# A change to a kernel

A Trainium2 kernel in raw Bass. Each change is traced through the code before it is run; then its result is given, and at the end why.

## The inputs

From the reference program:

~~~python
kernel_name = 'mk_gps_d2_gnn_r16_7c32ef'
~~~

The reference program's inputs, by name, type and shape:

~~~text
x: float32 [6250, 256]
src: int32 [100000]
dst: int32 [100000]
edge_weight: float32 [100000]
L0_gnn_weight: float32 [256, 256]
L0_gnn_bias: float32 [256]
L0_mix_Wq: float32 [256, 256]
L0_mix_bq: float32 [256]
L0_mix_Wk: float32 [256, 256]
L0_mix_bk: float32 [256]
L0_mix_Wv: float32 [256, 256]
L0_mix_bv: float32 [256]
L0_mix_Wo: float32 [256, 256]
L0_mix_bo: float32 [256]
L0_mix_W1: float32 [256, 1024]
L0_mix_b1: float32 [1024]
L0_mix_W2: float32 [1024, 256]
L0_mix_b2: float32 [256]
L0_mix_ln1_g: float32 [256]
L0_mix_ln1_b: float32 [256]
L0_mix_ln2_g: float32 [256]
L0_mix_ln2_b: float32 [256]
L0_ffn_gamma: float32 [256]
L0_ffn_beta: float32 [256]
L0_ffn_Wr: float32 [256, 8]
L0_ffn_br: float32 [8]
L0_ffn_W1: float32 [8, 256, 512]
L0_ffn_b1: float32 [8, 512]
L0_ffn_W2: float32 [8, 512, 256]
L0_ffn_b2: float32 [8, 256]
L1_gnn_W: float32 [256, 256]
L1_gnn_att_src: float32 [4, 64]
L1_gnn_att_dst: float32 [4, 64]
L1_gnn_bias: float32 [256]
L1_mix_w_qkv: float32 [768, 256, 5]
L1_mix_bn_gamma: float32 [768]
L1_mix_bn_beta: float32 [768]
L1_mix_w_dw: float32 [768, 1, 5]
L1_mix_w_pw: float32 [768, 32, 1]
L1_mix_w_res: float32 [256, 512, 1]
L1_mix_b_res: float32 [256]
L1_ffn_sW1: float32 [256, 256]
L1_ffn_sb1: float32 [256]
L1_ffn_sW2: float32 [256, 128]
L1_ffn_sb2: float32 [128]
L1_ffn_sW3: float32 [128, 256]
L1_ffn_sb3: float32 [256]
L1_ffn_eW1: float32 [4, 256, 128]
L1_ffn_eb1: float32 [4, 128]
L1_ffn_eW2: float32 [4, 128, 64]
L1_ffn_eb2: float32 [4, 64]
L1_ffn_eW3: float32 [4, 64, 256]
L1_ffn_eb3: float32 [4, 256]
L1_ffn_gW: float32 [256, 4]
L1_ffn_gb: float32 [4]
~~~

## The kernel

This version passes the check below. Parts that the changes do not touch are left out, as marked.

~~~python
import math
from contextlib import ExitStack
import numpy as np
import concourse.bass as bass
from concourse import mybir
F32 = mybir.dt.float32
I32 = mybir.dt.int32
U32 = mybir.dt.uint32
BF16 = mybir.dt.bfloat16
ALU = mybir.AluOpType
ACT = mybir.ActivationFunctionType
AX = mybir.AxisListType
P = 128
N = 6250
D = 256
T = (N + P - 1) // P
# ... lines 17 to 19 left out
STEPS = 18
HALF = STEPS // 2
# ... lines 22 to 24 left out
GROUP = 7
HEADS = 8
FF = 1024
NEXP, HID = 8, 512
CQ = 768
TBL = D + 12
BIG = 1.0e30
EPS = 1e-5
MAXNORM = float(np.float32(1.0 - 1e-5))
ATANH_MAX = math.atanh(MAXNORM)
# ... lines 35 to 53 left out
def newton_rsqrt(dve, out, x, tmp):
    dve.tensor_scalar(out.bitcast(I32), x.bitcast(I32), -0.5, 1597463007.0, ALU.mult, ALU.add)
    dve.drain()
    for _ in range(3):
        if x.shape[-1] == 1:
            dve.scalar_tensor_tensor(tmp, out, x, out, ALU.mult, ALU.mult)
        else:
            dve.tensor_tensor(tmp, out, x, ALU.mult)
            dve.drain()
            dve.tensor_tensor(tmp, tmp, out, ALU.mult)
        dve.drain()
        dve.tensor_scalar(tmp, tmp, -0.5, 1.5, ALU.mult, ALU.add)
        dve.drain()
        dve.tensor_tensor(out, out, tmp, ALU.mult)
        dve.drain()
def normalise(dve, out, x, stats, mv, rs, tmp, wait_for_out=None):
    dve.bn_stats(stats, x)
    dve.drain()
    dve.bn_aggr(mv, stats)
    dve.drain()
    dve.tensor_scalar(mv[:, 1:2], mv[:, 1:2], EPS, None, ALU.add)
    dve.drain()
    newton_rsqrt(dve, rs, mv[:, 1:2], tmp)
    if wait_for_out:
        wait_for_out()
    dve.tensor_scalar(out, x, mv[:, 0:1], rs, ALU.subtract, ALU.mult)
def uses_before(t, b):
    return t * 8 - 8 * b
def over_pairs(eng, step, first=0, count=T):
    with eng.Fori(0, count // 2) as i:
        step(i * 2 + first, 0)
        step(i * 2 + (first + 1), 1)
    if count % 2:
        step(first + count - 1, (count - 1) % 2)
def build_edge_tables(nc, g):
    with ExitStack() as ctx:
        sb = lambda n, s, d=F32: ctx.enter_context(nc.sbuf_tensor(n, s, d))
        sem = lambda n: g.semaphore(nc, ctx, n)
# ... lines 92 to 104 left out
        turned = ctx.enter_context(nc.psum_tensor("et_turned", [P, 5, P], F32))
# ... lines 106 to 108 left out
        stats, mv = sb("et_stats", [P, GROUP, 6]), sb("et_mv", [P, GROUP, 2])
        variance, tmp = sb("et_variance", [P, T]), sb("et_tmp", [P, T])
        GW = STEPS * GROUP
# ... lines 112 to 218 left out
def layer0_projections(nc, g):
    with ExitStack() as ctx:
        sb = lambda n, s, d=F32: ctx.enter_context(nc.sbuf_tensor(n, s, d))
        sem = lambda n: g.semaphore(nc, ctx, n)
        bank = lambda n: ctx.enter_context(nc.psum_tensor(n, [P, 512], F32))
# ... lines 224 to 234 left out
        turned, sum_ps = bank("a_turned"), bank("a_sumps")
# ... lines 236 to 241 left out
        def turns(eng, step):
            step(0, 0)
            with eng.Fori(0, (T - 3) // 2) as i:
                step(i * 2 + 1, 1)
                step(i * 2 + 2, 0)
            step(T - 2, 1)
            step(T - 1, 0)
# ... lines 249 to 260 left out
            def step(t, b):
                sp.wait_ge(s["sup_ready"], t + 3)
                sp.dma_start(g.sup_table[bass.ds(t * P, P), :], sup[:, b, :]).then_inc(sup_stored[b], 16)
# ... lines 264 to 282 left out
            def step(t, b):
                if not among_last(t, 1):
                    act.wait_ge(s["sup_done"], t)
                    copy_turned(t + 1, 1 - b)
                act.wait_ge(s["lin_ready"], t + 1)
                act.activation(k_exp[:, b, :], k_lin[:, b, :], ACT.Exp).then_inc(s["k_exp_ready"], 1)
                act.wait_ge(s["phi_ready"], t + 1)
                act.wait_ge(s["q_done"], t + 1)
                for h in range(2):
                    act.activation(q_exp[:, b, h * P:(h + 1) * P], q_ps[b][:, h * P:(h + 1) * P], ACT.Exp, bias=b_q[:, h:h + 1])
                for h in range(2):
                    last = act.activation(q_pos[:, b, h * P:(h + 1) * P], q_ps[b][:, h * P:(h + 1) * P], ACT.Relu, bias=b_q[:, h:h + 1])
                last.then_inc(s["q_ready"], 1)
                act.wait_ge(s["sup_done"], t + 1)
                act.wait_ge(sup_stored[b], uses_before(t, b))
                act.copy(sup[:, b, :], sup_ps[b][:, 0:D]).then_inc(s["sup_ready"], 1)
# ... lines 299 to 355 left out
            def turn(t, b):
                pe.wait_ge(s["xn_ready"], t + 1)
                pe.wait_ge(s["xt_ready"], t)
                for h in range(2):
                    last = pe.transpose(turned[:, h * P:(h + 1) * P], xn[:, b, h * P:(h + 1) * P], g.ident[:, :])
                last.then_inc(s["x_turned"], 1)
# ... lines 362 to 390 left out
def layer0_edges_of_any_order(nc, g):
    with ExitStack() as ctx:
        sb = lambda n, s, d=F32: ctx.enter_context(nc.sbuf_tensor(n, s, d))
        sem = lambda n: g.semaphore(nc, ctx, n)
# ... lines 395 to 397 left out
        messages, spread = sb("ga_messages", [P, D]), sb("ga_spread", [P, P])
# ... lines 399 to 401 left out
        spread_ready, product_done, edges_used, stored = sem("ga_spread_ready"), sem("ga_product_done"), sem("ga_edges_used"), sem("ga_stored")
# ... lines 403 to 427 left out
        def _(dve):
            general = dve.value_load(g.general[0:1, 0:1], min_val=0, max_val=1)
            with dve.If(general > 0):
                dve.wait_ge(base_made, 1)
                dve.wait_ge(x_in, 16)
                with dve.Fori(0, EC) as c:
# ... lines 434 to 438 left out
                    with dve.Fori(0, T) as t:
                        at = bass.ds(t, 1)
# ... lines 441 to 456 left out
def layer1_edges_of_any_order(nc, g):
    with ExitStack() as ctx:
        sb = lambda n, s, d=F32: ctx.enter_context(nc.sbuf_tensor(n, s, d))
        sem = lambda n: g.semaphore(nc, ctx, n)
        rows = sb("gb_rows", [P, T, TBL])
        source, target, target_f = sb("gb_source", [P, 1], I32), sb("gb_target", [P, P], I32), sb("gb_targetf", [P, P])
        messages, ones, node_id = sb("gb_messages", [P, TBL]), sb("gb_ones", [P, P]), sb("gb_nodeid", [P, T])
        diagonal, scores = sb("gb_diagonal", [P, 4, P]), sb("gb_scores", [P, 4, P])
        penalty, alpha, turned = sb("gb_penalty", [P, P]), sb("gb_alpha", [P, 4, P]), sb("gb_turned", [P, 4, P])
        top, decay, part = sb("gb_top", [P, 4]), sb("gb_decay", [P, 4]), sb("gb_part", [P, 4])
        scores_ps, turned_ps, product = (ctx.enter_context(nc.psum_tensor("gb_ps" + n, [P, 512], F32)) for n in "abc")
# ... lines 468 to 508 left out
        def _(dve):
            general = dve.value_load(g.general[0:1, 0:1], min_val=0, max_val=1)
            with dve.If(general > 0):
                dve.wait_ge(s["constants"], 1)
                dve.wait_ge(s["rows_in"], 16)
                with dve.Fori(0, EC) as c:
# ... lines 515 to 523 left out
                    with dve.Fori(0, T) as t:
                        at = bass.ds(t, 1)
# ... lines 526 to 573 left out
def layer0_graph_and_attention(nc, g):
    with ExitStack() as ctx:
        sb = lambda n, s, d=F32: ctx.enter_context(nc.sbuf_tensor(n, s, d))
        sem = lambda n: g.semaphore(nc, ctx, n)
        bank = lambda n: ctx.enter_context(nc.psum_tensor(n, [P, 512], F32))
# ... lines 579 to 581 left out
        messages = sb("b_messages", [P, 2, STEPS, D])
        sources = sb("b_sources", [P, 2, STEPS], I32)
        spread = sb("b_spread", [P, 2, HALF, P])
# ... lines 585 to 591 left out
        stats, mv, rs, tmp = sb("b_stats", [P, 6]), sb("b_mv", [P, 2]), sb("b_rs", [P, 1]), sb("b_tmp", [P, 1])
        agg_ps, attn_ps, out_ps, turned_ps, down_ps = (bank("b_" + n) for n in ("agg", "attn", "outp", "turn", "down"))
# ... lines 594 to 601 left out
        def turns(eng, step, last):
            step(0, 0, True)
            with eng.Fori(0, PAIRS) as i:
                step(i * 2 + 1, 1, False)
                step(i * 2 + 2, 0, False)
            last(T - 1, 0)
# ... lines 608 to 617 left out
            def step(t, b):
                sp.wait_ge(s["x_free"], t + 1)
                sp.dma_start(x_in[:, b, :], g.x_plus[bass.ds(t * P, P), :]).then_inc(x_loaded[b], 16)
# ... lines 621 to 623 left out
            def step(t, b):
                pool.wait_ge(s["messages_free"], t + 1)
                pool.tensor_copy(sources[:, b, :], g.e_src[:, bass.ds(t * STEPS, STEPS)]).then_inc(s["sources_ready"], 1)
                pool.wait_ge(s["sources_ready"], t + 1)
                pool.sem_inc(s["gathers_begun"], 1)
                for j in range(STEPS):
                    pool.indirect_dma_start(messages[:, b, j, :], None, g.sup_table[:, :],
                                            bass.IndirectOffsetOnAxis(ap=sources[:, b, j:j + 1], axis=0)).then_inc(messages_in[b], 16)
# ... lines 632 to 638 left out
            def step(t, b, first):
                copy_sums(t, b)
                act.wait_ge(s["turned_done"], t + 1)
                act.copy(h1_t[:, :, :], turned_ps[:, 0:D].rearrange("p (c n) -> p c n", c=2)).then_inc(s["h1t_ready"], 1)
                for u in range(2):
                    act.wait_ge(s["up_done"], t * 2 + u + 1)
                    for c in range(4):
                        chunk = act.activation(hidden[:, u * 4 + c, :], up_ps[u][:, c * P:(c + 1) * P], ACT.Relu, bias=b_1[:, u * 4 + c:u * 4 + c + 1])
                    chunk.then_inc(s["hidden_ready"], 1)
# ... lines 648 to 663 left out
                dve.tensor_tensor(ratio[:, :, :], attn_ps[:, 0:D].rearrange("p (c n) -> p c n", c=2), inverse[:, :, :], ALU.mult).then_inc(s["ratio_ready"], 1)
# ... lines 665 to 695 left out
            def step(t, b, first, final=False):
                attention(t, b)
                if not final:
                    spread_edges(t + 1, 0)
                first_norm(t, b)
                if not final:
                    spread_edges(t + 1, 1)
                if not first:
                    second_norm(t - 1, 1 - b)
# ... lines 705 to 747 left out
                pe.sem_inc(s["messages_free"], 1)
# ... lines 749 to 766 left out
def layer0_experts(nc, g):
    with ExitStack() as ctx:
        sb = lambda n, s, d=F32: ctx.enter_context(nc.sbuf_tensor(n, s, d))
        sem = lambda n: g.semaphore(nc, ctx, n)
        bank = lambda n: ctx.enter_context(nc.psum_tensor(n, [P, 512], F32))
# ... lines 772 to 785 left out
        second = sb("d_second", [P, NEXP])
        weight_t = sb("d_weightt", [NEXP, P])
        stats, mv, rs, tmp = sb("d_stats", [P, 6]), sb("d_mv", [P, 2]), sb("d_rs", [P, 1]), sb("d_tmp", [P, 1])
# ... lines 789 to 812 left out
        def _(act):
# ... lines 814 to 816 left out
            def exponent(t, b):
# ... lines 818 to 822 left out
            def step(t, b, final):
                for e in range(NEXP):
                    act.wait_ge(s["up_done"], t * NEXP + e + 1)
                    for c in range(HC):
                        last = act.activation(hidden[:, e % 2, c, :], up_ps[e % 2][:, c * P:(c + 1) * P], ACT.Gelu,
                                              bias=b_1[:, e * HC + c:e * HC + c + 1])
                    last.then_inc(s["hidden_ready"], 1)
                    if not final and e == 4:
                        copy_turned(t + 1, 1 - b)
                    if not final and e == 5:
                        exponent(t + 1, 1 - b)
                    if not final and e == 7:
                        copy_weights(t + 1, 1 - b)
# ... lines 836 to 841 left out
        def _(dve):
            def rows(t):
                return g.xn[:, bass.ds(t, 1), :].rearrange("p a n -> p (a n)")
# ... lines 845 to 860 left out
                dve.tensor_tensor(gap[:, :], top[:, 1:2], top[:, 0:1], ALU.subtract).then_inc(s["gap_ready"], 1)
# ... lines 862 to 875 left out
                dve.tensor_tensor(weight[:, b, :], weight[:, b, :], second[:, :], ALU.add).then_inc(s["weight_ready"], 1)
# ... lines 877 to 902 left out
        def _(pe):
            def turn(t, b):
                pe.wait_ge(s["xe_ready"], t + 1)
                for c in range(2):
                    last = pe.transpose(turned_ps[:, c * P:(c + 1) * P], xe[:, b, c * P:(c + 1) * P], g.ident[:, :])
                last.then_inc(s["turned_done"], 1)
# ... lines 909 to 932 left out
            def step(t, b, final):
                for e in range(NEXP):
                    up(t, b, e)
                    if not final:
                        if e == 4:
                            turn(t + 1, 1 - b)
                        if e == 5:
                            route(t + 1, 1 - b)
                        if e == 7:
                            turn_weights(t + 1, 1 - b)
                    if e:
                        down(t, b, e - 1)
                if not final:
                    biases(t + 1, 1 - b)
                down(t, b, NEXP - 1)
# ... lines 948 to 951 left out
def layer1_projections(nc, g):
    with ExitStack() as ctx:
        sb = lambda n, s, d=F32: ctx.enter_context(nc.sbuf_tensor(n, s, d))
        sem = lambda n: g.semaphore(nc, ctx, n)
        bank = lambda n: ctx.enter_context(nc.psum_tensor(n, [P, 512], F32))
# ... lines 957 to 961 left out
        stats, mv_one, mv = sb("c_stats", [P, 6]), sb("c_mvone", [P, 2]), sb("c_mv", [P, T, 2])
        mean, var, rstd, rstd_log = (sb("c_" + n, [P, T]) for n in ("mean", "var", "rstd", "rstdlog"))
        norm2, inv, clipped, sq, series, log_up, log_down, tmp, small = (sb("c_s" + str(i), [P, T]) for i in range(9))
# ... lines 965 to 983 left out
            def step(t, b):
                sp.wait_ge(s["table_ready"], t + 1)
                sp.dma_start(g.att_table[bass.ds(t * P, P), :], table[:, b, :]).then_inc(table_out[b], 16)
                sp.wait_ge(s["conv_ready"], t + 1)
                sp.dma_start(g.conv[bass.ds(t, 1), :, :].rearrange("a (c p) n -> p (a c) n", p=P), conv[:, b, :, :]).then_inc(conv_out[b], 16)
# ... lines 989 to 1003 left out
            def step(t, b):
                act.wait_ge(s["turned_done"], t + 1)
                act.copy(pair_t[:, b, :, :], turned_ps[:, :].rearrange("p (c n) -> p c n", c=4)).then_inc(s["pairt_ready"], 1)
                act.wait_ge(s["projected"], t + 1)
                act.wait_ge(s["dst_taken"], t + 1)
                act.copy(table[:, b, 0:D + 4], att_ps[:, 0:D + 4]).then_inc(s["table_ready"], 1)
                act.wait_ge(conv_out[b], uses_before(t, b))
                act.wait_ge(s["stats_taken"], t)
                act.copy(conv[:, b, 0:4, :], conv_ps0[:, :].rearrange("p (c n) -> p c n", c=4))
                act.copy(conv[:, b, 4:6, :], conv_ps1[:, 0:2 * P].rearrange("p (c n) -> p c n", c=2)).then_inc(s["conv_ready"], 1)
            over_pairs(act, step)
        @block.vector
        def _(dve):
# ... lines 1017 to 1075 left out
            def rows(t, b):
                dve.wait_ge(s["turned_done"], t)
                x2 = g.xn[:, bass.ds(t, 1), :].rearrange("p a n -> p (a n)")
                at = bass.ds(t, 1)
                dve.tensor_scalar(pair[:, b, 0, :], x2, mean[:, at], rstd[:, at], ALU.subtract, ALU.mult)
                dve.tensor_scalar(pair[:, b, 1, :], x2, mean[:, at], rstd_log[:, at], ALU.subtract, ALU.mult).then_inc(s["pair_ready"], 1)
            def step(t, b, final=False):
                if not final:
                    rows(t + 1, 1 - b)
                dve.wait_ge(s["projected"], t + 1)
                dve.tensor_copy(own_score[:, :, :].rearrange("p k h -> p (k h)"), att_ps[:, D:D + 8])
                dve.tensor_copy(g.a_dst[:, bass.ds(t, 1), :].rearrange("p a n -> p (a n)"), att_ps[:, D + 4:D + 8])
                dve.drain()
                dve.wait_ge(table_out[b], uses_before(t, b))
                own = table[:, b, D + 4:D + 8]
                dve.tensor_tensor(own, own_score[:, 0, :], own_score[:, 1, :], ALU.add)
                dve.drain()
                dve.scalar_tensor_tensor(own, own, 0.2, own, ALU.mult, ALU.max).then_inc(s["dst_taken"], 1)
                dve.wait_ge(s["conv_ready"], t + 1)
                for c in range(6):
                    last = dve.bn_stats(g.conv_stats[:, c, bass.ds(t, 1), :].rearrange("p a n -> p (a n)"), conv[:, b, c, :])
                last.then_inc(s["stats_taken"], 1)
# ... lines 1098 to 1133 left out
def layer1_outputs(nc, g):
    with ExitStack() as ctx:
        sb = lambda n, s, d=F32: ctx.enter_context(nc.sbuf_tensor(n, s, d))
        sem = lambda n: g.semaphore(nc, ctx, n)
        bank = lambda n, d=F32: ctx.enter_context(nc.psum_tensor(n, [P, 2048 // (4 if d == F32 else 2)], d))
        S4 = STEPS * 4
        sources = sb("e_sources", [P, 2, STEPS], I32)
        messages = sb("e_messages", [P, 2, STEPS, TBL])
        own = sb("e_own", [P, 2, TBL])
        spread, spread_h, spread_t = sb("e_spread", [P, STEPS, P]), sb("e_spreadh", [P, STEPS, P], BF16), sb("e_spreadt", [P, STEPS, P], BF16)
        ident_h = sb("e_identh", [P, P], BF16)
        score, first = sb("e_score", [P, STEPS, 4]), sb("e_first4", [P, STEPS, 4])
        rows_t, run = sb("e_rowst", [S4, 2 * P]), sb("e_run", [S4, P])
        run_last, rest = sb("e_runlast", [P, STEPS, 4]), sb("e_rest", [P, STEPS, 4])
        run_h = sb("e_runh", [P, STEPS, 13], BF16)
        picked, picked_sum, absent = sb("e_picked", [P, STEPS, 13]), sb("e_pickedsum", [P, STEPS, 4]), sb("e_absent", [P, STEPS, 1])
# ... lines 1150 to 1152 left out
        fetched, fetched_sum = sb("e_fetched", [P, STEPS, 24]), sb("e_fetchedsum", [P, STEPS, 8])
        z = sb("e_z", [P, S4 + 4])
        ex = sb("e_ex", [P, 2, S4 + 4])
        agg, den = sb("e_agg", [P, D]), sb("e_den", [P, 4])
        b_gat = sb("e_bgat", [P, D])
        gat_neg, gat = sb("e_gatneg", [P, D]), sb("e_gat", [P, 2, D])
        conv_in = sb("e_conv", [P, 2, 6, P])
        bn_mv, bn_a, bn_b, bn_t, gamma, beta = sb("e_bnmv", [P, 6, 2]), sb("e_bna", [P, 6]), sb("e_bnb", [P, 6]), sb("e_bnt", [P, 6]), sb("e_gamma", [P, 6]), sb("e_beta", [P, 6])
# ... lines 1161 to 1171 stand in the diff
        x_w1, x_w2, x_w3 = sb("e_xw1", [P, 4, 2, P]), sb("e_xw2", [P, 4, 64]), sb("e_xw3", [64, 4, D])
        s_b1, s_b2, x_b1, x_b2 = sb("e_sb1", [P, 2]), sb("e_sb2", [P, 1]), sb("e_xb1", [P, 4]), sb("e_xb2", [64, 4])
        out_b = sb("e_outb", [5, D])
        g_w, g_b = sb("e_gw", [P, 2, 4]), sb("e_gb", [P, 4])
        hid_s, hid_x, hid_s2, hid_x2 = sb("e_hids", [P, 2, P]), sb("e_hidx", [P, 4, P]), sb("e_hids2", [P, P]), sb("e_hidx2", [64, 4, P])
        gate, gate_e, gate_m, gate_s = sb("e_gate", [P, 8]), sb("e_gatee", [P, 4]), sb("e_gatem", [P, 1]), sb("e_gates", [P, 1])
        top, best, best_f, gap, ratio, share = sb("e_top", [P, 8]), sb("e_best", [P, 8], U32), sb("e_bestf", [P, 8]), sb("e_gap", [P, 1]), sb("e_ratio", [P, 1]), sb("e_share", [P, 2])
        weight, second, weight_t = sb("e_weightx", [P, 5]), sb("e_second", [P, 4]), sb("e_weightt", [5, P])
        result = sb("e_result", [P, 2, D])
        st_ps = [bank("e_st0", BF16), bank("e_st1", BF16)]
        sc_ps, agg_ps, m_ps, f_ps = bank("e_sc"), bank("e_aggps"), [bank("e_m0"), bank("e_m1")], [bank("e_f0"), bank("e_f1")]
        names = ("weights identh sources_ready gathers_begun messages_free own_free spread_ready spreadh_ready scores_ready turned_rows rows_ready "
                 "run_ready run_turned st_done st_copied runh_ready picked_done picked_ready nodeh_ready fetched_done fetched_ready "
# ... lines 1185 to 1191 stand in the diff
        own_in = [sem("e_own_in0"), sem("e_own_in1")]
        conv_loaded = [sem("e_conv_in0"), sem("e_conv_in1")]
# ... lines 1194 to 1196 left out
        def one_turn(order, chains, t, b, on):
            G, X, F = chains
            parts = {"G": G(t + 1, 1 - b) if on[0] else {}, "X": X(t, b) if on[1] else {}, "F": F(t - 1, 1 - b) if on[2] else {}}
            for name in order:
                chain, part = name.split(".")
                if part in parts[chain]:
                    parts[chain][part]()
        def turns(eng, turn):
            turn(-1, 1, True, False, False)
            turn(0, 0, True, True, False)
            with eng.Fori(0, PAIRS - 1) as i:
                turn(i * 2 + 1, 1, True, True, True)
                turn(i * 2 + 2, 0, True, True, True)
            turn(T - 2, 1, True, True, True)
            turn(T - 1, 0, False, True, True)
            turn(T, 1, False, False, True)
        @block.sync
        def _(sp):
# ... lines 1215 to 1234 left out
            for r in range(4):
                part = slice(32 * r, 32 * r + 32)
# ... lines 1237 to 1259 left out
            sp.wait_ge(result_out[1], 16 * (T // 2))
        @block.gpsimd
# ... lines 1262 to 1277 stand in the diff
                def halves():
                    act.wait_ge(s["agg_done"], t)
                    act.wait_ge(s["spread_ready"], t + 1)
                    act.copy(spread_h[:, :, :], spread[:, :, :]).then_inc(s["spreadh_ready"], 1)
# ... lines 1282 to 1284 left out
                def turned():
# ... lines 1286 to 1288 left out
                def picks():
                    act.wait_ge(s["picked_done"], t + 1)
                    act.copy(picked[:, :, :], sc_ps[:, 0:STEPS * 13].rearrange("p (j n) -> p j n", j=STEPS)).then_inc(s["picked_ready"], 1)
                def fetches():
                    act.wait_ge(s["fetched_done"], t + 1)
                    act.copy(fetched[:, :, :], sc_ps[:, 0:STEPS * 24].rearrange("p (j n) -> p j n", j=STEPS)).then_inc(s["fetched_ready"], 1)
                def exps():
                    act.wait_ge(s["z_ready"], t + 1)
                    act.activation(ex[:, b, :], z[:, :], ACT.Exp).then_inc(s["ex_ready"], 1)
                def elu():
                    act.wait_ge(s["gat_neg"], t + 1)
                    act.activation(gat_neg[:, :], gat_neg[:, :], ACT.Exp).then_inc(s["gat_exp"], 1)
                return {"halves": halves, "rows": rows_, "turned": turned, "picks": picks, "fetches": fetches, "exps": exps, "elu": elu}
            def X(t, b):
                def relu():
# ... lines 1304 to 1307 left out
                def copies():
                    flat = cat[:, :, :].rearrange("p a n -> p (a n)")
                    act.wait_ge(s["mixed_ready"], t)
                    for r in range(2):
                        act.wait_ge(s["m_done"], t * 2 + r + 1)
                        act.copy(flat[:, r * 384:r * 384 + 384], m_ps[0][:, 0:384])
                        act.copy(flat[:, CQ + r * 384:CQ + r * 384 + 384], m_ps[1][:, 0:384]).then_inc(s["m_copied"], 1)
                    act.drain()
                    act.activation(squares[:, :], flat, ACT.Square, accum_out=norm2[:, :]).then_inc(s["norm2_ready"], 1)
                def scale():
                    act.wait_ge(s["scale1_ready"], t + 1)
                    act.activation(cat[:, :, 0:64], cat[:, :, 0:64], ACT.Relu, scale=scale1[:, :])
                    act.activation(cat[:, :, 64:96], cat[:, :, 64:96], ACT.Copy, scale=scale1[:, :]).then_inc(s["scaled_cat"], 1)
                def square3():
                    act.wait_ge(s["mixed_ready"], t + 1)
                    act.activation(squares[:, 0:512], mixed[:, :, :].rearrange("p a n -> p (a n)"), ACT.Square, accum_out=norm3[:, :]).then_inc(s["norm3_ready"], 1)
                def turned():
                    act.wait_ge(s["mixed_turned"], t + 1)
                    act.copy(mixed_t[:, :, :], f_ps[0][:, :].rearrange("p (c n) -> p c n", c=4)).then_inc(s["mixedt_ready"], 1)
                def square4():
                    act.drain()
                    act.wait_ge(s["ft_ready"], t + 1)
                    act.activation(squares[:, 0:D], ft[:, :], ACT.Square, accum_out=norm4[:, :]).then_inc(s["norm4_ready"], 1)
                def tanh():
                    act.wait_ge(s["length_ready"], t + 1)
                    act.activation(tanh4[:, :], length4[:, :], ACT.Tanh).then_inc(s["tanh_ready"], 1)
                return {"relu": relu, "copies": copies, "scale": scale, "square3": square3, "turned": turned, "square4": square4, "tanh": tanh}
            def F(t, b):
                def turned():
                    act.wait_ge(s["xf_turned"], t + 1)
                    act.copy(xf_t[:, :, :], f_ps[0][:, 0:D].rearrange("p (c n) -> p c n", c=2)).then_inc(s["xft_ready"], 1)
                def layer_1():
                    act.wait_ge(s["hidden1"], t + 1)
# ... lines 1341 to 1344 left out
                    last.then_inc(s["hidden1_ready"], 1)
                def gates():
                    act.wait_ge(s["gate_max"], t + 1)
                    act.activation(gate_e[:, :], gate[:, 0:4], ACT.Exp, bias=gate_m[:, :], accum_out=gate_s[:, :]).then_inc(s["gate_exp"], 1)
                def layer_2():
                    act.wait_ge(s["hidden2"], t + 1)
# ... lines 1351 to 1353 left out
                    last.then_inc(s["hidden2_ready"], 1)
                def ratios():
                    act.wait_ge(s["gap_ready"], t + 1)
                    act.activation(ratio[:, :], gap[:, :], ACT.Exp).then_inc(s["ratio_ready"], 1)
                def weights():
# ... lines 1359 to 1365 stand in the diff
            def turn(t, b, *on):
                one_turn(ORDER, (G, X, F), t, b, on)
            turns(act, turn)
        @block.vector
        def _(dve):
            def rows(t):
                return g.xn[:, bass.ds(t, 1), :].rearrange("p a n -> p (a n)")
            def heads(x):
                return x.rearrange("p (h n) -> p h n", h=4)
            def wide(x, n):
                return x.unsqueeze(2).broadcast_to([P, x.shape[1], n])
            def G(t, b):
                at = bass.ds(t * STEPS, STEPS)
# ... lines 1379 to 1387 stand in the diff
                def scan():
                    dve.wait_ge(s["rows_ready"], t + 1)
                    dve.tensor_tensor_scan(run[:, :], rows_t[:, P:2 * P], rows_t[:, 0:P], -BIG, ALU.add, ALU.max).then_inc(s["run_ready"], 1)
                def last_of_run():
                    dve.wait_ge(s["run_turned"], t + 1)
                    dve.tensor_tensor(run_last[:, :, :], sc_ps[:, 2 * P:2 * P + S4].rearrange("p (j n) -> p j n", j=STEPS), wide(g.e_last[:, at], 4), ALU.mult)
                    dve.tensor_copy(run_h[:, :, 12:13], wide(g.e_last[:, at], 1))
# ... lines 1395 to 1397 left out
                    dve.sem_inc(s["runh_ready"], 1)
                def node_max():
# ... lines 1400 to 1422 left out
                    dve.sem_inc(s["nodeh_ready"], 1)
                def exponents():
# ... lines 1425 to 1433 left out
                    dve.tensor_tensor(score[:, :, :], score[:, :, :], fetched_sum[:, :, 4:8], ALU.subtract)
                    dve.drain()
                    dve.tensor_scalar(z[:, 0:S4], score[:, :, :].rearrange("p j h -> p (j h)"), 0.0, None, ALU.min).then_inc(s["z_ready"], 1)
                def scale():
                    dve.wait_ge(s["ex_ready"], t + 1)
# ... lines 1439 to 1447 stand in the diff
                    own_ex = ex[:, b, S4:S4 + 4]
                    dve.tensor_tensor(heads(own[:, b, 0:D]), heads(own[:, b, 0:D]), wide(own_ex, 64), ALU.mult)
                    dve.tensor_tensor(own_den[:, :], own[:, b, D + 8:D + 12], own_ex, ALU.mult)
                    dve.drain()
                    dve.tensor_tensor(den[:, :], agg_ps[:, D:D + 4], own_den[:, :], ALU.add)
                    dve.drain()
                    dve.reciprocal(den[:, :], den[:, :])
                    dve.tensor_tensor(agg[:, :], agg_ps[:, 0:D], own[:, b, 0:D], ALU.add)
                    dve.drain()
                    dve.tensor_tensor(heads(agg[:, :]), heads(agg[:, :]), wide(den[:, :], 64), ALU.mult)
                    dve.drain()
                    dve.tensor_tensor(agg[:, :], agg[:, :], b_gat[:, :], ALU.add)
# ... lines 1460 to 1478 stand in the diff
                    dve.wait_ge(s["norm3_ready"], t)
                    q, k, v = cat[:, :, 0:32], cat[:, :, 32:64], cat[:, :, 64:96]
                    dve.tensor_scalar(divisor[:, :, :], v, 1e-15, None, ALU.add)
                    dve.reduce_sum(k_sum[:, :], k, axis=AX.X)
                    dve.drain()
                    dve.reciprocal(divisor[:, :, :], divisor[:, :, :])
                    dve.tensor_tensor(mixed[:, :, :], v, wide(k_sum[:, :], 32), ALU.mult)
                    dve.drain()
# ... lines 1487 to 1526 stand in the diff
                    dve.tensor_scalar(gate_m[:, :], gate_m[:, :], -1.0, None, ALU.mult).then_inc(s["gate_max"], 1)
                def gate_2():
                    dve.wait_ge(s["gate_exp"], t + 1)
                    dve.reciprocal(gate_s[:, :], gate_s[:, :])
                    dve.drain()
                    dve.tensor_scalar(gate[:, 0:4], gate_e[:, :], gate_s[:, :], None, ALU.mult)
                    dve.drain()
                    dve.max(top[:, :], gate[:, :])
                    dve.drain()
                    dve.tensor_tensor(gap[:, :], top[:, 1:2], top[:, 0:1], ALU.subtract).then_inc(s["gap_ready"], 1)
                    dve.max_index(best[:, :], top[:, :], gate[:, :])
                    dve.drain()
                    dve.tensor_copy(best_f[:, :], best[:, :])
                def gate_3():
                    dve.wait_ge(s["ratio_ready"], t + 1)
# ... lines 1542 to 1550 left out
                    dve.tensor_tensor(weight[:, 0:4], weight[:, 0:4], second[:, :], ALU.add).then_inc(s["weight_ready"], 1)
                def outputs():
# ... lines 1553 to 1555 left out
                    dve.tensor_tensor(res, rows(t), f_ps[1][:, 0:D], ALU.add)
                    for e, ps_ in enumerate((f_ps[0], m_ps[0], m_ps[1], f_ps[0])):
                        dve.drain()
                        dve.wait_ge(s["expert_done"], t * 4 + e + 1)
                        last = dve.scalar_tensor_tensor(res, ps_[:, 0:D], weight[:, e:e + 1], res, ALU.mult, ALU.add)
                        if e < 3:
                            last.then_inc(s["expert_used"], 1)
# ... lines 1563 to 1571 stand in the diff
            dve.memset(weight[:, 4:5], 1.0)
            dve.sem_inc(s["messages_free"], 2)
            dve.wait_ge(s["weights"], LOADS)
            for c in range(6):
                dve.bn_aggr(bn_mv[:, c, :], g.conv_stats[:, c, :, :].rearrange("p a n -> p (a n)"))
# ... lines 1577 to 1580 left out
            dve.tensor_scalar(bn_t[:, :], bn_t[:, :], -float(NP) * (NP - N) / float(N) ** 2, EPS, ALU.mult, ALU.add)
# ... lines 1582 to 1594 left out
            dve.sem_inc(s["bn_ready"], 1)
            turns(dve, turn)
        @block.tensor
        def _(pe):
            def G(t, b):
                def scores():
# ... lines 1601 to 1603 left out
                    pe.transpose(sc_ps[0:S4, P:2 * P], first[:, :, :].rearrange("p j h -> p (j h)"), g.ident[:, :]).then_inc(s["turned_rows"], 1)
                def turn_spread():
# ... lines 1606 to 1614 left out
                def turn_run():
                    pe.wait_ge(s["run_ready"], t + 1)
                    pe.transpose(sc_ps[:, 2 * P:2 * P + S4], run[:, :], g.ident[0:S4, 0:S4]).then_inc(s["run_turned"], 1)
                def pick():
# ... lines 1619 to 1622 left out
                def fetch():
# ... lines 1624 to 1628 left out
                def sums():
                    for half in range(2):
                        pe.wait_ge(s["scaled"], t * 2 + half + 1)
                        if half == 0:
                            pe.wait_ge(s["gat_neg"], t)
# ... lines 1634 to 1637 left out
                    pe.sem_inc(s["messages_free"], 1)
                return {"scores": scores, "turn_spread": turn_spread, "turn_run": turn_run, "pick": pick, "fetch": fetch, "sums": sums}
            def X(t, b):
                def lift():
                    pe.wait_ge(s["h_in"], t + 1)
                    for r in range(2):
                        pe.wait_ge(s["m_copied"], t * 2 + r)
# ... lines 1645 to 1650 left out
                    pe.sem_inc(s["lifted"], 1)
# ... lines 1652 to 1662 left out
                return {"lift": lift, "turn_mixed": turn_mixed, "residual": residual}
            def F(t, b):
                def turned():
                    pe.wait_ge(s["xf_ready"], t + 1)
                    pe.wait_ge(s["mixedt_ready"], t + 1)
                    for c in range(2):
                        last = pe.transpose(f_ps[0][:, c * P:(c + 1) * P], xf[:, c * P:(c + 1) * P], g.ident[:, :])
                    last.then_inc(s["xf_turned"], 1)
# ... lines 1671 to 1679 stand in the diff
                    for e in range(4):
                        for c in range(2):
                            last = pe.matmul(f_ps[0][:, e * P:(e + 1) * P], x_w1[:, e, c, :], xf_t[:, c, :], start=c == 0, stop=c == 1)
                    last.then_inc(s["hidden1"], 1)
                def layer_2():
                    pe.wait_ge(s["hidden1_ready"], t + 1)
                    for c in range(2):
                        pe.matmul(f_ps[1][:, 0:P], s_w2[:, c, :], hid_s[:, c, :], start=c == 0, stop=c == 1)
                    for e in range(4):
# ... lines 1689 to 1694 stand in the diff
                    pe.wait_ge(s["hidden2_ready"], t + 1)
                    pe.wait_ge(s["weightt_ready"], t + 1)
                    pe.matmul(f_ps[1][:, 0:D], hid_s2[:, :], s_w3[:, :], start=True, stop=False)
                    pe.matmul(f_ps[1][:, 0:D], weight_t[:, :], out_b[:, :], start=False, stop=True).then_inc(s["shared_done"], 1)
                    for e, ps_ in enumerate((f_ps[0], m_ps[0], m_ps[1], f_ps[0])):
                        if e == 3:
# ... lines 1701 to 1707 stand in the diff
            pe.wait_ge(s["weights"], LOADS)
            turns(pe, turn)
# ... lines 1710 to 1717 left out
def build(nc, g, stages=99):
    with ExitStack() as ctx:
        sb = lambda n, s, d=F32: ctx.enter_context(nc.sbuf_tensor(n, s, d))
        g.ident = sb("ident", [P, P])
        g.node = sb("node", [P, P])
# ... lines 1723 to 1725 left out
        g.e_src = sb("e_src", [P, T * STEPS], I32)
        g.e_dst, g.e_weight, g.e_last, g.e_first = (sb("e_" + n, [P, T * STEPS]) for n in ("dst", "weight", "last", "first"))
# ... lines 1728 to 1784 left out
~~~

## The check

Each version is built for the chip and then run in the instruction-level simulator with its race detector on. The run must end, and the outputs must be finite and agree with the reference within bounds. A version can fail by a data race, a semaphore race, a deadlock, NaN or inf, wrong values, a read of memory that it has not written, or a refusal by the build. The simulator fills memory that was never written with NaN and refuses most reads of bytes that still belong to an earlier tile.

## Change 1, to the kernel above

~~~diff
--- before.py
+++ after.py
@@ -1161,11 +1161,12 @@
         w_dw, w_pw = sb("e_wdw", [P, 6]), sb("e_wpw", [P, 6, P])
         cat = sb("e_cat", [P, 16, 96])
         squares = sb("e_squares", [P, 2 * CQ])
-        norm2, r1, t1, scale1 = sb("e_norm2", [P, 1]), sb("e_r1", [P, 1]), sb("e_t1", [P, 1]), sb("e_scale1", [P, 1])
+        norm2, r1, root_in, exponent, scale1 = (sb("e_" + n, [P, 1]) for n in ("norm2", "r1", "rootin", "exponent", "scale1"))
         k_sum, mixed, divisor = sb("e_ksum", [P, 16]), sb("e_mixed", [P, 16, 32]), sb("e_divisor", [P, 16, 32])
         norm3, scale3 = sb("e_norm3", [P, 1]), sb("e_scale3", [P, 1])
         mixed_t, w_res, b_res = sb("e_mixedt", [P, 4, P]), sb("e_wres", [P, 4, D]), sb("e_bres", [P, D])
         ft, norm4, r4, tanh4, length4 = sb("e_ft", [P, D]), sb("e_norm4", [P, 1]), sb("e_r4", [P, 1]), sb("e_tanh4", [P, 1]), sb("e_length4", [P, 1])
+        radius4 = sb("e_radius4", [P, 1])
         xf, xf_t = sb("e_xf", [P, D]), sb("e_xft", [P, 2, P])
         stats, mv, rs = sb("e_stats", [P, 6]), sb("e_mv", [P, 2]), sb("e_rs", [P, 1])
         s_w1, s_w2, s_w3 = sb("e_sw1", [P, 2, D]), sb("e_sw2", [P, 2, P]), sb("e_sw3", [P, D])
@@ -1185,7 +1186,7 @@
                  "z_ready ex_ready scaled agg_done gat_neg gat_exp "
                  "bn_ready h_in lifted m_done m_copied norm2_ready scale1_ready scaled_cat mixed_ready norm3_ready mixed_turned mixedt_ready res_done "
                  "ft_ready norm4_ready length_ready tanh_ready x3_ready "
-                 "xf_ready xf_turned xft_ready hidden1 hidden1_ready hidden2 hidden2_ready gate_max gate_exp gap_ready ratio_ready weight_ready weight_turned weightt_ready "
+                 "scale3_ready moments_ready rs_ready xf_ready xf_turned xft_ready hidden1 hidden1_ready hidden2 hidden2_ready gate_max gate_exp gap_ready ratio_ready weight_ready weight_turned weightt_ready "
                  "shared_done expert_done expert_used result_ready").split()
         s = {n: sem("e_" + n) for n in names}
         messages_in = [sem("e_messages_in0"), sem("e_messages_in1")]
@@ -1262,16 +1263,54 @@
         def _(pool):
             pool.memset(w_pw[:, :, :], 0.0)
             pool.drain()
+            pool.memset(exponent[:, :], -0.5)
             pool.tensor_copy(ident_h[:, :], g.ident[:, :]).then_inc(s["identh"], 1)
-            def step(t, b):
-                pool.wait_ge(s["messages_free"], t + 1)
-                pool.tensor_copy(sources[:, b, :], g.e_src[:, bass.ds(t * STEPS, STEPS)]).then_inc(s["sources_ready"], 1)
-                pool.wait_ge(s["sources_ready"], t + 1)
-                pool.sem_inc(s["gathers_begun"], 1)
-                for j in range(STEPS):
+            def inverse_root(out, x, low, op):
+                pool.tensor_scalar(root_in[:, :], x, low, None, op)
+                pool.drain()
+                pool.tensor_tensor(out, root_in[:, :], exponent[:, :], ALU.pow)
+                pool.drain()
+            def gather(t, b, part):
+                if part == 0:
+                    pool.wait_ge(s["messages_free"], t + 1)
+                    pool.tensor_copy(sources[:, b, :], g.e_src[:, bass.ds(t * STEPS, STEPS)]).then_inc(s["sources_ready"], 1)
+                    pool.wait_ge(s["sources_ready"], t + 1)
+                    pool.sem_inc(s["gathers_begun"], 1)
+                for j in range(part * STEPS // 3, (part + 1) * STEPS // 3):
                     pool.indirect_dma_start(messages[:, b, j, :], None, g.att_table[:, :],
                                             bass.IndirectOffsetOnAxis(ap=sources[:, b, j:j + 1], axis=0)).then_inc(messages_in[b], 16)
-            over_pairs(pool, step)
+            def X(t, b):
+                def cut(out, norm):
+                    inverse_root(r1[:, :], norm, 1e-30, ALU.max)
+                    return pool.tensor_scalar(out, r1[:, :], ATANH_MAX, 1.0, ALU.mult, ALU.min)
+                def scale_1():
+                    pool.wait_ge(s["norm2_ready"], t + 1)
+                    cut(scale1[:, :], norm2[:, :]).then_inc(s["scale1_ready"], 1)
+                def scale_3():
+                    pool.wait_ge(s["norm3_ready"], t + 1)
+                    pool.wait_ge(s["ft_ready"], t)
+                    cut(scale3[:, :], norm3[:, :]).then_inc(s["scale3_ready"], 1)
+                def length():
+                    pool.wait_ge(s["norm4_ready"], t + 1)
+                    inverse_root(r4[:, :], norm4[:, :], 1e-30, ALU.max)
+                    pool.tensor_tensor(length4[:, :], root_in[:, :], r4[:, :], ALU.mult).then_inc(s["length_ready"], 1)
+                return {"scale_1": scale_1, "scale_3": scale_3, "length": length}
+            def F(t, b):
+                def root():
+                    pool.wait_ge(s["moments_ready"], t + 1)
+                    inverse_root(rs[:, :], mv[:, 1:2], EPS, ALU.add)
+                    pool.sem_inc(s["rs_ready"], 1)
+                return {"root": root}
+            def G(t, b):
+                if isinstance(t, int) and t >= T - 1:
+                    return {}
+                return {"first": lambda: gather(t + 1, 1 - b, 0), "second": lambda: gather(t + 1, 1 - b, 1), "third": lambda: gather(t + 1, 1 - b, 2)}
+            ORDER = "F.root G.first X.scale_1 G.second X.scale_3 G.third X.length".split()
+            def turn(t, b, *on):
+                one_turn(ORDER, (G, X, F), t, b, on)
+            for part in range(3):
+                gather(0, 0, part)
+            turns(pool, turn)
         @block.scalar
         def _(act):
             def G(t, b):
@@ -1359,7 +1398,7 @@
                     act.wait_ge(s["weight_turned"], t + 1)
                     act.copy(weight_t[:, :], m_ps[0][0:5, 0:P]).then_inc(s["weightt_ready"], 1)
                 return {"turned": turned, "layer_1": layer_1, "gates": gates, "layer_2": layer_2, "ratios": ratios, "weights": weights}
-            ORDER = ("G.halves F.turned X.relu G.rows X.copies G.turned F.layer_1 F.gates X.scale G.picks F.layer_2 F.ratios X.square3 "
+            ORDER = ("G.halves G.rows F.turned X.relu X.copies G.turned F.layer_1 F.gates X.scale G.picks F.layer_2 F.ratios X.square3 "
                      "G.fetches F.weights X.turned G.exps X.square4 X.tanh G.elu").split()
             act.wait_ge(s["weights"], LOADS)
             act.wait_ge(s["bn_ready"], 1)
@@ -1379,9 +1418,7 @@
                 def build():
                     dve.wait_ge(s["agg_done"], t)
                     dve.wait_ge(s["spreadh_ready"], t)
-                    for j in range(STEPS):
-                        last = dve.tensor_scalar(spread[:, j, :], g.node[:, :], g.e_dst[:, bass.ds(t * STEPS + j, 1)], None, ALU.is_equal)
-                    last.then_inc(s["spread_ready"], 1)
+                    dve.tensor_tensor(spread[:, :, :], g.node[:, :].unsqueeze(1).broadcast_to([P, STEPS, P]), wide(g.e_dst[:, at], P), ALU.is_equal).then_inc(s["spread_ready"], 1)
                     dve.wait_ge(messages_in[b], uses_before(t, b) * STEPS + 16 * STEPS)
                     dve.tensor_copy(score[:, :, :], messages[:, b, :, D:D + 4])
                     dve.tensor_copy(first[:, :, :], wide(g.e_first[:, at], 4)).then_inc(s["scores_ready"], 1)
@@ -1439,9 +1476,8 @@
                     for half in range(2):
                         part = slice(half * HALF, half * HALF + HALF)
                         e = ex[:, b, half * HALF * 4:(half + 1) * HALF * 4]
-                        for j in range(half * HALF, half * HALF + HALF):
-                            mj = heads(messages[:, b, j, 0:D])
-                            dve.tensor_tensor(mj, mj, wide(ex[:, b, 4 * j:4 * j + 4], 64), ALU.mult)
+                        features = messages[:, b, part, 0:D].rearrange("p j (h n) -> p j h n", h=4)
+                        dve.tensor_tensor(features, features, e.rearrange("p (j h) -> p j h", h=4).unsqueeze(3).broadcast_to([P, HALF, 4, 64]), ALU.mult)
                         dve.tensor_copy(messages[:, b, part, D:D + 4], e.rearrange("p (j h) -> p j h", h=4)).then_inc(s["scaled"], 1)
                 def finish():
                     dve.wait_ge(s["agg_done"], t + 1)
@@ -1460,19 +1496,14 @@
                     dve.drain()
                     dve.tensor_scalar(gat_neg[:, :], agg[:, :], 0.0, None, ALU.min).then_inc(s["gat_neg"], 1)
                     dve.sem_inc(s["own_free"], 1)
+                def elu():
                     dve.wait_ge(s["gat_exp"], t + 1)
                     dve.scalar_tensor_tensor(gat[:, b, :], agg[:, :], 0.0, gat_neg[:, :], ALU.max, ALU.add)
                     dve.drain()
                     dve.tensor_scalar(gat[:, b, :], gat[:, b, :], -1.0, None, ALU.add)
                     dve.drain()
-                return {"build": build, "scan": scan, "last_of_run": last_of_run, "node_max": node_max, "exponents": exponents, "scale": scale, "finish": finish}
+                return {"build": build, "scan": scan, "last_of_run": last_of_run, "node_max": node_max, "exponents": exponents, "scale": scale, "finish": finish, "elu": elu}
             def X(t, b):
-                def scale_1():
-                    dve.wait_ge(s["norm2_ready"], t + 1)
-                    dve.tensor_scalar(norm2[:, :], norm2[:, :], 1e-30, None, ALU.max)
-                    dve.drain()
-                    newton_rsqrt(dve, r1[:, :], norm2[:, :], t1[:, :])
-                    dve.tensor_scalar(scale1[:, :], r1[:, :], ATANH_MAX, 1.0, ALU.mult, ALU.min).then_inc(s["scale1_ready"], 1)
                 def attend():
                     dve.wait_ge(s["scaled_cat"], t + 1)
                     dve.wait_ge(s["mixedt_ready"], t)
@@ -1487,40 +1518,33 @@
                     dve.tensor_tensor(mixed[:, :, :], mixed[:, :, :], q, ALU.mult)
                     dve.drain()
                     dve.tensor_tensor(mixed[:, :, :], mixed[:, :, :], divisor[:, :, :], ALU.mult).then_inc(s["mixed_ready"], 1)
-                def scale_3():
-                    dve.wait_ge(s["norm3_ready"], t + 1)
-                    dve.tensor_scalar(norm3[:, :], norm3[:, :], 1e-30, None, ALU.max)
-                    dve.drain()
-                    newton_rsqrt(dve, r1[:, :], norm3[:, :], t1[:, :])
-                    dve.tensor_scalar(scale3[:, :], r1[:, :], ATANH_MAX, 1.0, ALU.mult, ALU.min)
-                    dve.drain()
                 def tangent():
                     dve.wait_ge(s["res_done"], t + 1)
+                    dve.wait_ge(s["scale3_ready"], t + 1)
                     dve.scalar_tensor_tensor(ft[:, :], f_ps[1][:, 0:D], scale3[:, :], b_res[:, :], ALU.mult, ALU.add).then_inc(s["ft_ready"], 1)
-                def length():
-                    dve.wait_ge(s["norm4_ready"], t + 1)
-                    dve.tensor_scalar(norm4[:, :], norm4[:, :], 1e-30, None, ALU.max)
-                    dve.drain()
-                    newton_rsqrt(dve, r4[:, :], norm4[:, :], t1[:, :])
-                    dve.tensor_tensor(length4[:, :], norm4[:, :], r4[:, :], ALU.mult).then_inc(s["length_ready"], 1)
                 def sum_up():
                     dve.wait_ge(s["tanh_ready"], t + 1)
-                    dve.scalar_tensor_tensor(length4[:, :], tanh4[:, :], MAXNORM, r4[:, :], ALU.min, ALU.mult)
+                    dve.scalar_tensor_tensor(radius4[:, :], tanh4[:, :], MAXNORM, r4[:, :], ALU.min, ALU.mult)
                     dve.tensor_tensor(gat[:, b, :], gat[:, b, :], rows(t), ALU.add)
                     dve.drain()
-                    dve.scalar_tensor_tensor(rows(t), ft[:, :], length4[:, :], gat[:, b, :], ALU.mult, ALU.add)
+                    dve.scalar_tensor_tensor(rows(t), ft[:, :], radius4[:, :], gat[:, b, :], ALU.mult, ALU.add)
                     dve.drain()
                     dve.sem_inc(s["x3_ready"], 1)
-                return {"scale_1": scale_1, "attend": attend, "scale_3": scale_3, "tangent": tangent, "length": length, "sum_up": sum_up}
+                return {"attend": attend, "tangent": tangent, "sum_up": sum_up}
             def F(t, b):
+                def moments():
+                    dve.bn_stats(stats[:, :], rows(t))
+                    dve.drain()
+                    dve.bn_aggr(mv[:, :], stats[:, :]).then_inc(s["moments_ready"], 1)
                 def norm():
-                    normalise(dve, xf[:, :], rows(t), stats[:, :], mv[:, :], rs[:, :], t1[:, :],
-                              lambda: dve.wait_ge(s["xf_turned"], t))
+                    dve.wait_ge(s["rs_ready"], t + 1)
+                    dve.wait_ge(s["xf_turned"], t)
+                    dve.tensor_scalar(xf[:, :], rows(t), mv[:, 0:1], rs[:, :], ALU.subtract, ALU.mult)
                     dve.drain()
                     dve.sem_inc(s["xf_ready"], 1)
                 def gate_1():
                     dve.wait_ge(s["hidden1"], t + 1)
-                    dve.tensor_tensor(gate[:, 0:4], m_ps[1][:, 0:4], g_b[:, :], ALU.add)
+                    dve.tensor_tensor(gate[:, 0:4], agg_ps[:, 264:268], g_b[:, :], ALU.add)
                     dve.drain()
                     dve.tensor_reduce(gate_m[:, :], gate[:, 0:4], AX.X, ALU.max)
                     dve.drain()
@@ -1563,9 +1587,9 @@
                     dve.drain()
                     dve.sem_inc(s["expert_used"], 1)
                     dve.sem_inc(s["result_ready"], 1)
-                return {"norm": norm, "gate_1": gate_1, "gate_2": gate_2, "gate_3": gate_3, "outputs": outputs}
-            ORDER = ("G.build F.norm G.scan F.gate_1 X.scale_1 G.last_of_run F.gate_2 X.attend G.node_max F.gate_3 X.scale_3 "
-                     "G.exponents F.outputs G.scale X.tangent X.length G.finish X.sum_up").split()
+                return {"moments": moments, "norm": norm, "gate_1": gate_1, "gate_2": gate_2, "gate_3": gate_3, "outputs": outputs}
+            ORDER = ("F.moments G.build F.norm G.scan G.last_of_run F.gate_1 G.node_max X.attend F.gate_2 G.exponents F.gate_3 "
+                     "G.scale F.outputs X.tangent G.finish X.sum_up G.elu").split()
             def turn(t, b, *on):
                 one_turn(ORDER, (G, X, F), t, b, on)
             dve.memset(gate[:, :], -1.0)
@@ -1671,9 +1695,9 @@
                 def layer_1():
                     pe.wait_ge(s["xft_ready"], t + 1)
                     pe.wait_ge(s["ft_ready"], t + 1)
-                    pe.wait_ge(s["m_copied"], 2 * T if isinstance(t, int) and t == T - 1 else t * 2 + 4)
+                    pe.wait_ge(s["gat_neg"], T if isinstance(t, int) and t == T - 1 else t + 2)
                     for c in range(2):
-                        pe.matmul(m_ps[1][:, 0:4], xf_t[:, c, :], g_w[:, c, :], start=c == 0, stop=c == 1)
+                        pe.matmul(agg_ps[:, 264:268], xf_t[:, c, :], g_w[:, c, :], start=c == 0, stop=c == 1)
                     for o in range(2):
                         for c in range(2):
                             pe.matmul(f_ps[1][:, o * P:(o + 1) * P], s_w1[:, c, o * P:(o + 1) * P], xf_t[:, c, :], start=c == 0, stop=c == 1)
@@ -1689,6 +1713,7 @@
                         last = pe.matmul(f_ps[0][0:64, e * P:(e + 1) * P], x_w2[:, e, :], hid_x[:, e, :], start=True, stop=True)
                     last.then_inc(s["hidden2"], 1)
                 def weights():
+                    pe.wait_ge(s["m_copied"], 2 * T if isinstance(t, int) and t == T - 1 else t * 2 + 4)
                     pe.wait_ge(s["weight_ready"], t + 1)
                     pe.transpose(m_ps[0][0:5, 0:P], weight[:, :], g.ident[:, :]).then_inc(s["weight_turned"], 1)
                 def outputs():
@@ -1701,7 +1726,7 @@
                             pe.wait_ge(s["expert_used"], t * 4 + 1)
                         pe.matmul(ps_[:, 0:D], hid_x2[:, e, :], x_w3[:, e, :], start=True, stop=True).then_inc(s["expert_done"], 1)
                 return {"turned": turned, "layer_1": layer_1, "layer_2": layer_2, "weights": weights, "outputs": outputs}
-            ORDER = ("G.scores F.turned X.lift G.turn_spread G.turn_run F.layer_1 G.pick F.layer_2 F.weights G.fetch F.outputs "
+            ORDER = ("G.scores F.turned G.turn_run X.lift G.turn_spread F.layer_1 G.pick F.layer_2 F.weights G.fetch F.outputs "
                      "X.turn_mixed X.residual G.sums").split()
             def turn(t, b, *on):
                 one_turn(ORDER, (G, X, F), t, b, on)
~~~

### Trace

1. Hunks in order.
   - SBUF names: `t1` goes; `root_in`, `exponent` and `radius4` come, each [P,1].
   - Semaphores: `scale3_ready`, `moments_ready` and `rs_ready` are added.
   - Pool: `exponent` memset, `inverse_root`, gathers in three parts, chains X/F/G and their `ORDER`.
   - Scalar: `ORDER` moves `G.rows` ahead of `F.turned`.
   - Vector `build` and `scale`: loops become one wide instruction each, on `spread` and `messages`.
   - Vector `finish` is split into `finish` and `elu`; the root work leaves; `moments` and `norm` replace `normalise`; `gate_1` reads `agg_ps[:, 264:268]`; new `ORDER`.
   - Tensor `layer_1`: the gate matmul moves from `m_ps[1]` to `agg_ps`, and its wait becomes `gat_neg`; the `m_copied` wait moves to `weights`; new `ORDER`.

2. Gather counts. T = 49. Before the turns Pool runs `gather(0,0,0..2)`. Turn t runs G(t+1), which is `gather(t+2, b)`: turn -1 gathers 1 into slot 1, turn 0 gathers 2 into slot 0, turn 46 gathers 48 into slot 0. Turn 47 gives G(48), where `t >= T - 1` returns `{}`. Parts are 0-6, 6-12 and 12-18, so 18 DMAs and 288 increments per gather, which matches `uses_before(t, b) * STEPS + 16 * STEPS`. `gather(2)` wants `messages_free` at 3: 2 from `dve.sem_inc(s["messages_free"], 2)` and 1 from `sums` of 0 in turn -1. Every node is fetched once.

3. Is `exponent` written before its first read? `pool.memset(exponent[:, :], -0.5)` precedes the chains, and each `inverse_root` has `pool.drain()` before the `pow`. The operands are [P,1] SBUF tensors, and each Q7 core stays on its own partitions. The Trainium skill does not say whether GpSimd has `pow`; nothing printed contradicts it.

4. Can `root_in` be overwritten while `length` still reads it? `length` ends in a `tensor_tensor` of `root_in` with no drain, and the next Pool writer is `root` in the next turn. `root` waits `moments_ready`; `moments` follows `sum_up` in Vector order; `sum_up` waited `tanh_ready`, and tanh waited `length_ready`, posted by that read. Ordered. `r1` between `scale_1` and `scale_3` has a drain before the second `pow`.

5. Cross-engine scalars.
   - `scale1`: Pool waits `norm2_ready`, posted by a Square after `act.drain()`, so the previous `scale` reads are over.
   - `scale3`: `pool.wait_ge(s["ft_ready"], t)` follows the previous tangent's read.
   - `r4`: `norm4_ready` follows `ft_ready`, which follows the preceding `sum_up` in Vector order with its drain.
   - `mv`: Vector's next `bn_aggr` follows its wait on `rs_ready`, posted after Pool's drain. `rs` is likewise closed by `moments_ready`, which follows the drained `norm`.
   - `radius4` is written and read on Vector with a drain between.

6. Does the gate in `agg_ps` collide with `sums`? In turn t, F is t-1, so `layer_1` waits `gat_neg` at t+1. `finish` of node t ran in turn t-1 and gave exactly t+1; for F(48) the constant is 49. So Vector's reads of the aggregate are finished before PE writes columns 264:268. The next `sums` waits `scaled`, and `scale` follows the drained `gate_1` in the Vector order. Columns end at 268 of 512. A `start` here clears the bank's bits, per the Trainium skill's PSUM page, but no `sums` group is open then.

7. `m_ps` after the moved wait: `layer_1` now touches only `f_ps` and `agg_ps`. `weights` waits `m_copied` at 2(t-1)+4 = 2t+2, given by `copies` of X(t) in the same turn, before it writes `m_ps[0]`. The outputs come later. Closed.

8. Wide instructions: `build` compares [P,18,128] views; `scale` multiplies a [P,9,4,64] view of `messages` in place by `ex` broadcast on the last dim. Same elements as the loops.

9. Now the orders, turn 1: G = 2, X = 1, F = 0.
   - Vector: `F.moments G.build F.norm G.scan G.last_of_run F.gate_1 G.node_max X.attend F.gate_2 G.exponents F.gate_3 G.scale ...`.
   - PE: `G.scores F.turned G.turn_run X.lift G.turn_spread F.layer_1 G.pick F.layer_2 F.weights G.fetch F.outputs ...`.
   - Scalar: `... F.layer_2 F.ratios X.square3 G.fetches F.weights ...`.

   The early part can go on: `moments` feeds `root`, `rows_` feeds `scan`, `run_ready` feeds `turn_run`, `copies` feeds `scale_1`, `gate_1` feeds `gates`, and `picks` feeds `node_max`.

10. Question: can Vector leave `G.exponents` before `F.gate_3`? `exponents` subtracts `fetched_sum[:, :, 4:8]`. `fetched` is written by Scalar in `fetches`, after `act.wait_ge(s["fetched_done"], t + 1)`, and followed by `fetched_ready`. The wait inside `exponents` stands in lines left out. Its place follows from the data: the names list runs `nodeh_ready fetched_done fetched_ready`, `node_max` ends at `nodeh_ready`, and `exponents` is the chain part that consumes the fetched values.
    For G = 2, the fetched count must reach 3, so PE must execute `G.fetch` of turn 1.

11. What stands before that fetch on PE? `F.weights` of node 0: `pe.wait_ge(s["weight_ready"], t + 1)`, value 1. The only printed increment of `weight_ready` in this function closes `gate_3`: `dve.tensor_tensor(weight[:, 0:4], ...).then_inc(s["weight_ready"], 1)`. Vector's `F.gate_3` now stands after `G.exponents`. So PE waits for Vector's `gate_3`, Vector waits in `exponents` for `fetched_ready`, Scalar waits in `fetches` for `fetched_done`, and PE's fetch sits behind `weights`. The cycle is complete.

12. Does an earlier turn supply the count? Turns -1 and 0 run with F off, so `parts["F"]` is empty, `weights` is skipped, and they pass with fetched counts 1 and 2 and `weight_ready` at 0. In turn 1 no credit exists: `weight_ready` starts at 0 and the visible preloads touch `messages_free` only. `one_turn` issues strictly by the list, and each engine's waits stand in its own program order. Under the old Vector order, `F.gate_3 X.scale_3 G.exponents`, `gate_3` came first, which matched PE's `F.weights G.fetch`; the diff moved Vector's side without moving PE's pair.

13. Remaining places: `elu` at the end of Vector's turn waits `gat_exp`, and Scalar's `G.elu` follows `tanh`, fed by Pool's `length` and Vector's `tangent`; no cycle. `G.halves G.rows` at the front of Scalar waits on `spread_ready` and PE `scores`, both of which precede `F.norm`'s outputs.

14. Weighing. The buffer and PSUM moves of steps 3 to 8 close. The order cycle of steps 10 to 12 holds on every schedule and is met in turn 1, the first trip of the loop. It rests on one unseen wait, which the data flow requires. The forecast is that PE, Vector and Scalar stop on each other.

Verdict before the run: it deadlocks (chance of passing: 4 in 100).

### Result

The version deadlocked.

~~~text
DeadlockException: Deadlock detected!
simulate(): machine quiescent with 13 timeline(s) still parked — deadlock:
  Core 0: ACT waits for PE, PE waits for DVE, DVE waits for ACT.
  The program has branches, so an instruction said to be still to come may never run.
  Core 0: ACT is stuck at I-5258 (TensorCopy, kernel.py:1333): e_fetched_done (Sem229) is 2 and must be >= 3. PE I-6846 (Matmult, kernel.py:1651) would add 1, but comes 19 instructions after I-6824, where PE is stuck; 2 more instructions would add to it.
  Core 0: PE is stuck at I-6824 (Matmult, kernel.py:1718): e_weight_ready (Sem127) is 0 and mus
~~~

## Trying a fix

Steps 10 to 12 found it: ACT lacks `fetched_done` (2 of 3), PE lacks `weight_ready` (0; its target is cut off), DVE is in `exponents`. Likewise `G.scale` before `F.outputs` closes a second cycle: `ex_ready`, `mixed_turned`, `expert_used`. Vector's order can cure both.

~~~diff
--- before.py
+++ after.py
@@ -1589,6 +1589,6 @@
                     dve.sem_inc(s["result_ready"], 1)
                 return {"moments": moments, "norm": norm, "gate_1": gate_1, "gate_2": gate_2, "gate_3": gate_3, "outputs": outputs}
-            ORDER = ("F.moments G.build F.norm G.scan G.last_of_run F.gate_1 G.node_max X.attend F.gate_2 G.exponents F.gate_3 "
-                     "G.scale F.outputs X.tangent G.finish X.sum_up G.elu").split()
+            ORDER = ("F.moments G.build F.norm G.scan G.last_of_run F.gate_1 G.node_max F.gate_2 X.attend F.gate_3 G.exponents "
+                     "F.outputs G.scale X.tangent G.finish X.sum_up G.elu").split()
             def turn(t, b, *on):
                 one_turn(ORDER, (G, X, F), t, b, on)
~~~

`gate_3` now frees PE's `weights` and fetch before `exponents` waits. `outputs` posts `expert_used` before `scale` needs `ex_ready`, so PE reaches `turn_mixed` and Scalar reaches `exps`. Keeping `attend` between `gate_2` and `gate_3` supplies drains behind the undrained `best_f` copy, and drains in `exponents` cover `weight` before `outputs`. No count or space changes. The remaining risk is a left-out wait, or a race in the new Pool and wide instructions, which the deadlock may have hidden. Chance of passing: 82 in 100.

The patched version passed the check.

The run confirms that the order passes the check; it was not run on a chip. The patch cures the printed cycle. It gives up `gate_3` behind `exponents` and `outputs` behind `scale`. Swapping PE's `F.weights G.fetch` should also open the printed cycle, but it would leave the likely second one, and it was not run. "DVE is in `exponents`" was likely, not reported: its wait is left out, as is `turn_mixed`'s post of `mixed_turned`. The moves of `outputs` and `gate_2` were not tested alone.

## Why change 1 failed

Each engine executes its parts strictly in its own list's order. A part that waits must therefore not stand ahead of the part through which its own supplier is released. The first kernel also had PE's `F.weights G.fetch`, and its Vector order `F.gate_3 X.scale_3 G.exponents` protected that pair.

A second cycle, likely and never reached by the failing run, follows the same rule. Vector's `scale` needs Scalar's `exps`, which stands behind `X.turned`. That needs PE's `turn_mixed`, which stands behind PE's `F.outputs`, and this needs Vector's `outputs`, moved behind `scale`. Before the change the old Vector order had `F.outputs G.scale`.

A chip would hang too: the waits are in each engine's own program order, and the Trainium skill's page on hangs lists unsatisfiable semaphore waits as a cause.

The trace in hindsight. The forecast was right, and steps 10 to 12 decided it. Step 10 rested on the left-out wait of `exponents`; the message's "DVE waits for ACT" supports it without naming the semaphore. Step 2's gather counts hold. Step 13 missed the likely second cycle: Vector's `G.scale` had been moved ahead of `F.outputs`. The failing run stopped in turn 1 and settled neither step 13's "no cycle" for `elu` nor steps 3 to 8 on data. The patched version leaves those lines as they are, and its pass found no fault in them under the check.

To carry over. When a change reorders the parts of one engine's software-pipelined turn, walk every engine's list together for the first turn in which all chains are on and for the turns at either end, and check that each wait's supplier does not stand, directly or through other engines, behind a wait for something that the waiting engine posts only later.
